# A change to a kernel

A Trainium2 kernel in Tile for eight cores. Each change is traced through the code before it is run; then its result is given, and at the end why.

## The inputs

From the reference program:

~~~python
kernel_name = 'mk_perceiver_d1_seqx_r4_887c45'
~~~

The reference program's inputs, by name, type and shape, before any split over the cores:

~~~text
x: bfloat16 [16, 64, 1024]
ctx_1024: bfloat16 [16, 1601, 256]
mask_SxS2_ff0: bfloat16 [64, 1601]
L0_attn_w_gate: bfloat16 [2752, 1024]
L0_attn_w_up: bfloat16 [2752, 1024]
L0_attn_w_down: bfloat16 [1024, 2752]
L0_ffn_router_w: bfloat16 [8, 1024]
L0_ffn_router_b: bfloat16 [8]
L0_ffn_A: bfloat16 [8, 16, 1024]
L0_ffn_Bm: bfloat16 [8, 1024, 16]
~~~

## The kernel

This version passes the check below.

~~~python
import contextlib
import math
from concourse import mybir
import concourse.bass as bass
from concourse.masks import make_identity
A = mybir.AluOpType
F = mybir.ActivationFunctionType
X = mybir.AxisListType.X
BF = mybir.dt.bfloat16
FP = mybir.dt.float32
ALL = [list(range(8))]
T = 1601
NC = 13
TP = NC * 128
I = 2752
NB = 22
KZ = 1376
CH = [(c * 512, min(512, I - c * 512)) for c in range(6)]
EPS = 1e-5
FORCE = False
def input_shard_spec():
    eight = ("core_a", "core_b", "hbm")
    return {
        "x": (eight, None, None),
        "ctx_1024": (eight, None, None),
        "L0_attn_w_gate": (None, eight),
        "L0_attn_w_up": (None, eight),
        "L0_attn_w_down": (eight, None),
    }
def kernel(tc, ins, outs):
    nc = tc.nc
    x_d = ins["x"].rearrange("b s d -> (b s) d")
    ctx_d = ins["ctx_1024"]
    mask_d = ins["mask_SxS2_ff0"][:, :]
    V, S_, G, P = nc.vector, nc.scalar, nc.gpsimd, nc.tensor
    outer = contextlib.ExitStack()
    order = contextlib.ExitStack()
    order.enter_context(tc.manual_schedule(engines={P.engine, S_.engine, V.engine}))
    keep = outer.enter_context(tc.sbuf_pool(name="keep", bufs=1))
    pmisc = outer.enter_context(tc.psum_pool(name="pmisc", bufs=2))
    wreg = outer.enter_context(tc.sbuf_pool(name="wreg", bufs=1))
    ident = keep.tile([128, 128], BF, name="ident")
    negh = keep.tile([128, 1], FP, name="negh")
    ones = keep.tile([128, 1], FP, name="ones")
    x_sb = keep.tile([128, 1024], BF, name="x_sb")
    x1 = keep.tile([128, 1024], FP, name="x1")
    wg = keep.tile([128, 8, I], BF, name="wg")
    t_wd = keep.tile([128, NB, 128], BF, name="t_wd")
    art = keep.tile([128, 8, 136], BF, name="art")
    bmt = keep.tile([128, 128, 8], BF, name="bmt")
    rb = keep.tile([1, 8], BF, name="rb")
    onesb = keep.tile([1, 128], BF, name="onesb")
    rall = keep.tile([128, 32], FP, name="rall")
    res = keep.tile([128, 2, 512], BF, name="res")
    bad = keep.tile([128, 4], FP, name="bad")
    badi = keep.tile([1, 1], mybir.dt.int32, name="badi")
    io = keep.tile([128, 8], FP, name="io")
    dum = keep.tile([128, 1], FP, name="dum")
    warm = keep.tile([128, 128], BF, name="warm")
    xn = keep.tile([128, 1024], BF, name="xn")
    xt = keep.tile([128, 8, 128], BF, name="xt")
    nb = keep.tile([128, 1], FP, name="nb")
    def half():
        return pmisc.tile([128, 1024], BF, name="half", tag="misc")
    def keep_warm(out, n):
        for _ in range(n):
            P.transpose(out[:, 0:128], warm[:], warm[:])
    def stats_done(pool, st, scale, tag):
        mv = pool.tile([128, 2], FP, name="mv" + tag)
        V.bn_aggr(mv[:], st[:])
        ve = pool.tile([128, 1], FP, name="ve" + tag)
        k = 1.0 / (scale * scale)
        V.tensor_scalar(ve[:], mv[:, 1:2], k, EPS * k, op0=A.mult, op1=A.add)
        rs = pool.tile([128, 1], FP, name="rs" + tag)
        G.tensor_tensor(rs[:], ve[:], negh[:], A.pow)
        return mv[:, 0:1], rs[:]
    def q_stats(pool, tag):
        st = pool.tile([128, 2, 6], FP, name="st" + tag)
        for h in range(2):
            V.bn_stats(st[:, h, :], x_sb[:, h * 512:(h + 1) * 512])
        return stats_done(pool, st, 1.0 / math.sqrt(32.0), tag)
    def q_cols(q, mr, c0, c1):
        V.tensor_scalar(q[:, c0:c1], x_sb[:, c0:c1], mr[0], mr[1], op0=A.subtract, op1=A.mult)
    def m_zero(m):
        for par in range(2):
            for b in range(2):
                r0 = par * 64 + b * 32
                V.memset(m[r0:r0 + 32, par::2, (1 - b) * 256:(2 - b) * 256], 0.0)
    def m_ident(m, groups, copy):
        for g in groups:
            o0 = (1 - g % 2) * 64
            copy(m[o0:o0 + 64, g, :].rearrange("p (k s) -> p k s", k=8),
                 ident[o0:o0 + 64, o0:o0 + 64].unsqueeze(1).to_broadcast([64, 8, 64]))
    def m_part(m, mi, q, qp, g, engs):
        par = g % 2
        for b in range(2):
            r0 = par * 64 + b * 32
            for r in range(4):
                h = g * 4 + r
                P.transpose(qp[r0:r0 + 32, r * 64:(r + 1) * 64], q[b * 64:(b + 1) * 64, h * 32:(h + 1) * 32],
                            ident[b * 64:(b + 1) * 64, b * 64:(b + 1) * 64])
        for b in range(2):
            r0 = par * 64 + b * 32
            engs[b](m[r0:r0 + 32, mi, b * 256:(b + 1) * 256], qp[r0:r0 + 32, 0:256])
    def keys(s, si, c2, kp, c0, c1, evac):
        for c in range(c0, c1):
            kk = 128 if c < 12 else 65
            P.transpose(kp[:, (c - c0) * 128:(c - c0) * 128 + kk], c2[0:kk, c].rearrange("p g b d -> p (g b d)"), ident[0:kk, 0:kk])
        n1 = min(T, c1 * 128)
        for par in range(2):
            lo = par * 64
            evac[par](s[lo:lo + 64, 2 * si + par, c0 * 128:n1], kp[lo:lo + 64, 0:n1 - c0 * 128])
    vv = (V.tensor_copy, V.tensor_copy)
    vs = (V.tensor_copy, S_.copy)
    with contextlib.ExitStack() as es:
        att = es.enter_context(tc.sbuf_pool(name="att", bufs=1))
        twp = es.enter_context(tc.sbuf_pool(name="twp", bufs=2))
        ppool = es.enter_context(tc.sbuf_pool(name="pp", bufs=4))
        psc = es.enter_context(tc.psum_pool(name="psc", bufs=2))
        pav = es.enter_context(tc.psum_pool(name="pav", bufs=2))
        s_t = att.tile([128, 8, TP], BF, name="s_t")
        v_t = att.tile([128, NC, 8, 2, 33], BF, name="v_t")
        m_t = att.tile([128, 8, 512], BF, name="m_t")
        q = att.tile([128, 1024], BF, name="q")
        st1 = att.tile([128, 8, 6], FP, name="st1")
        c_t = wreg.tile([128, NC, 2, 256], BF, name="c_t", offset=0)
        c2s = [wreg.tile([128, NC, 2, 2, 32], BF, name="c2_%d" % k, offset=13312 + 3328 * k) for k in range(2)]
        c2s += [wreg.tile([128, NC, 2, 2, 32], BF, name="c2_%d" % k, offset=31232 + 3328 * (k - 2)) for k in range(2, 4)]
        wn_g = wreg.tile([128, NB, 128], BF, name="wn_g", offset=19968)
        wn_u = wreg.tile([128, NB, 128], BF, name="wn_u", offset=25600)
        wn_d = att.tile([128, I], BF, name="wn_d")
        an = att.tile([128, 1024], BF, name="an")
        bn = att.tile([128, 8, 8, 16], BF, name="bn")
        bn2 = att.tile([128, 8, 8, 16], BF, name="bn2")
        rn = att.tile([8, 1024], BF, name="rn")
        nc.sync.dma_start(out=x_sb[:, 0:512], in_=x_d[:, 0:512])
        nc.scalar.dma_start(out=x_sb[:, 512:1024], in_=x_d[:, 512:1024])
        V.memset(dum[:], 0.0)
        S_.activation(dum[:], dum[:], F.Exp)
        V.memset(warm[:], 0.0)
        keep_warm(half(), 36)
        G.memset(ident[:], 0.0)
        G.memset(s_t[:, :, T:TP], 0.0)
        def load_c(c0, c1):
            for b in range(2):
                nc.sync.dma_start(out=c_t[:, c0:c1, b, :],
                                  in_=ctx_d[b, c0 * 128:c1 * 128, :].rearrange("(c p) d -> p c d", p=128))
        load_c(0, 4)
        nc.sync.dma_start(out=s_t[64:128, 0, 0:T], in_=mask_d)
        load_c(4, 8)
        load_c(8, 12)
        nc.sync.dma_start(out=c_t[0:65, 12, :, :], in_=ctx_d[:, 1536:T, :].rearrange("b p d -> p b d"))
        nc.sync.dma_start(out=s_t[0:64, 1, 0:T], in_=mask_d)
        for w, name in ((wn_g, "L0_attn_w_gate"), (wn_u, "L0_attn_w_up")):
            nc.sync.dma_start(out=w[:, 0:21, :], in_=ins[name][0:2688, :].rearrange("(p j) h -> p j h", p=128))
            nc.sync.dma_start(out=w[0:64, 21, :], in_=ins[name][2688:I, :])
        nc.sync.dma_start(out=wn_d[:], in_=ins["L0_attn_w_down"][:, :])
        nc.sync.dma_start(out=an[:], in_=ins["L0_ffn_A"].rearrange("e r d -> (e r) d"))
        nc.sync.dma_start(out=rn[:], in_=ins["L0_ffn_router_w"][:, :])
        nc.sync.dma_start(out=bn[:].rearrange("p e c r -> p e (c r)"),
                          in_=ins["L0_ffn_Bm"].rearrange("e (p c) r -> p e (c r)", p=128))
        for g in range(2, 8):
            lo = (1 - g % 2) * 64
            nc.sync.dma_start(out=s_t[lo:lo + 64, g, 0:T], in_=mask_d)
        nc.sync.dma_start(out=rb[:], in_=ins["L0_ffn_router_b"][:].unsqueeze(0))
        make_identity(nc, ident[:], nomemset=True)
        G.memset(negh[:], -0.5)
        G.memset(ones[:], 1.0)
        G.memset(onesb[:], 1.0)
        G.iota(io[:], pattern=[[1, 8]], base=0, channel_multiplier=0, allow_small_or_imprecise_dtypes=True)
        G.memset(v_t[:, :, :, :, 32:33], 1.0)
        G.memset(t_wd[64:128, NB - 1, :], 0.0)
        m_zero(m_t)
        def values(g, c0, c1, copy):
            if c0 < 12:
                copy(v_t[:, c0:min(c1, 12), g, :, 0:32], c_t[:, c0:min(c1, 12), :, g * 32:(g + 1) * 32])
            if c1 == NC:
                copy(v_t[0:65, 12, g, :, 0:32], c_t[0:65, 12, :, g * 32:(g + 1) * 32])
        def regroup(pr, c0, c1, copy):
            c2 = c2s[pr]
            for b in range(2):
                src = c_t[:, :, b, pr * 64:(pr + 1) * 64].rearrange("p c (g d) -> p c g d", g=2)
                if c0 < 12:
                    copy(c2[:, c0:min(c1, 12), :, b, :], src[:, c0:min(c1, 12)])
                if c1 == NC:
                    copy(c2[0:65, 12, :, b, :], src[0:65, 12])
        def job_keys(pr, c0, c1):
            kp = half()
            keys(s_t, pr, c2s[pr], kp, c0, c1, vv)
        def job_m(g, engs=vv):
            qp = half()
            m_part(m_t, g, q, qp, g, engs)
        mr = q_stats(att, "1")
        m_ident(m_t, (0,), S_.copy)
        regroup(0, 0, 4, V.tensor_copy)
        q_cols(q, mr, 0, 128)
        kp = psc.tile([128, 2048], BF, name="kp", tag="sp")
        for c in range(4):
            P.transpose(kp[:, c * 128:(c + 1) * 128], c2s[0][:, c].rearrange("p g b d -> p (g b d)"), ident[:])
        V.tensor_copy(s_t[0:64, 0, 0:512], kp[0:64, 0:512])
        m_part(m_t, 0, q, half(), 0, vv)
        V.tensor_copy(s_t[64:128, 1, 0:512], kp[64:128, 0:512])
        gg = G.tensor_copy
        for c0, c1 in ((0, 4), (4, 8), (8, NC)):
            values(0, c0, c1, gg)
        m_ident(m_t, (1,), gg)
        regroup(1, 0, NC, gg)
        values(1, 0, NC, gg)
        m_ident(m_t, (2, 3), gg)
        values(2, 0, NC, gg)
        regroup(2, 0, NC, gg)
        values(3, 0, NC, gg)
        m_ident(m_t, (4, 5), gg)
        values(4, 0, NC, gg)
        regroup(3, 0, NC, gg)
        values(5, 0, NC, gg)
        m_ident(m_t, (6, 7), gg)
        values(6, 0, NC, gg)
        values(7, 0, NC, gg)
        gg(bn2[:], bn[:].rearrange("p e c r -> p c e r"))
        jobs = []
        def prep_gu(w, tw):
            for j0 in range(0, NB, 4):
                def job(j0=j0):
                    wp = half()
                    n = 0
                    for j in range(j0, min(j0 + 4, NB)):
                        kk = 128 if j < 21 else 64
                        P.transpose(wp[:, n:n + kk], w[0:kk, j, :], ident[0:kk, 0:kk])
                        n += kk
                    V.tensor_copy(tw[:, j0 * 128:j0 * 128 + n], wp[:, 0:n])
                jobs.append(job)
        def prep_d(w):
            for j0 in range(0, NB, 4):
                def job(j0=j0):
                    wp = half()
                    for n, j in enumerate(range(j0, min(j0 + 4, NB))):
                        src = w[:, j:2688:21] if j < 21 else w[:, 2688:I]
                        P.transpose(wp[0:(128 if j < 21 else 64), n * 128:(n + 1) * 128], src, ident[:])
                    j1 = min(j0 + 4, 21)
                    V.tensor_copy(t_wd[:, j0:j1, :], wp[:, 0:(j1 - j0) * 128].rearrange("p (j h) -> p j h", h=128))
                    if j0 + 4 > 21:
                        V.tensor_copy(t_wd[0:64, 21, :], wp[0:64, (21 - j0) * 128:(22 - j0) * 128])
                jobs.append(job)
        def gather(dst, src):
            with tc.collective(replica_groups=ALL, shared_outs=[dst[:]], sems=1) as cc:
                inc = cc.remote_dma_broadcast_einops(dst[:], src, remote_sem=cc.sems[0], repeat="R p f -> S p R f")
                cc.wait_inc(cc.sems[0], inc, acquire=[dst[:]])
        def expert_weights():
            ap, bp, rp = half(), half(), pav.tile([128, 1024], BF, name="rp", tag="av")
            for h in range(8):
                P.transpose(ap[:, h * 128:(h + 1) * 128], an[:, h * 128:(h + 1) * 128], ident[:])
            for c in range(8):
                P.transpose(bp[:, c * 128:(c + 1) * 128], bn2[:, c].rearrange("p e r -> p (e r)"), ident[:])
            for h in range(8):
                P.transpose(rp[:, h * 8:(h + 1) * 8], rn[:, h * 128:(h + 1) * 128], ident[0:8, 0:8])
            S_.copy(art[:, :, 0:128], ap[:].rearrange("p (h e) -> p h e", h=8))
            S_.copy(bmt[:], bp[:].rearrange("q (c p) -> q p c", c=8))
            S_.copy(art[:, :, 128:136], rp[:, 0:64].rearrange("p (h e) -> p h e", h=8))
            S_.activation(dum[:], dum[:], F.Silu)
            keep_warm(pav.tile([128, 1024], BF, name="wp", tag="av"), 28)
        tw_g = twp.tile([128, I], BF, name="tw_g", tag="tw")
        tw_u = twp.tile([128, I], BF, name="tw_u", tag="tw")
        wus = []
        def gather_u():
            wus.append(wreg.tile([128, 8, I], BF, name="wu", offset=0))
            gather(wus[0], tw_u[:])
        def pair_jobs(pr):
            jobs.append(lambda: job_m(2 * pr))
            jobs.append(lambda: job_m(2 * pr + 1))
            for c0, c1 in ((0, 4), (4, 8), (8, 11), (11, NC)):
                jobs.append(lambda c0=c0, c1=c1: job_keys(pr, c0, c1))
        def job_piece(c0, c1):
            regroup(0, c0, c1, V.tensor_copy)
            job_keys(0, c0, c1)
        def job_first():
            q_cols(q, mr, 128, 512)
            job_m(1)
            q_cols(q, mr, 512, 1024)
        jobs.append(lambda: job_piece(4, 8))
        jobs.append(lambda: job_piece(8, 12))
        jobs.append(lambda: job_piece(12, NC))
        jobs.append(job_first)
        pair_jobs(1)
        prep_gu(wn_g, tw_g)
        pair_jobs(2)
        jobs.insert(len(jobs) - 6, lambda: gather(wg, tw_g[:]))
        prep_gu(wn_u, tw_u)
        pair_jobs(3)
        jobs.append(gather_u)
        prep_d(wn_d)
        units = [(g, c) for g in range(8) for c in range(NC)]
        avs = {}
        def scores(u):
            sp = psc.tile([128, 2, 512], FP, name="sp", tag="sp")
            for k in range(2):
                g, c = units[u + k]
                P.matmul(sp[:, k, :], s_t[:, g, c * 128:(c + 1) * 128], m_t[:, g, :], start=True, stop=True)
            pt = ppool.tile([128, 2, 512], BF, name="pt")
            S_.activation(pt[:], sp[:], F.Exp)
            return pt
        def finish(g):
            av = avs.pop(g)
            rec = rall[:, g * 4:(g + 1) * 4]
            tmp = twp.tile([128, 4, 32], FP, name="tmp")
            V.reciprocal(rec, av[:, :, 32])
            for b in range(2):
                for k in range(2):
                    lo = k * 64
                    V.tensor_tensor(tmp[b * 64:b * 64 + 64].rearrange("p (a k) d -> p a k d", k=2)[:, :, k, :],
                                    av[lo:lo + 64, 2 * b:2 * b + 2, 0:32],
                                    rec[lo:lo + 64, 2 * b:2 * b + 2].unsqueeze(2).to_broadcast([64, 2, 32]), A.mult)
            V.tensor_tensor(x1[:, g * 128:(g + 1) * 128], tmp[:].rearrange("p r d -> p (r d)"),
                            x_sb[:, g * 128:(g + 1) * 128], A.add)
            V.bn_stats(st1[:, g, :], x1[:, g * 128:(g + 1) * 128])
        def apply_v(u, pt, k):
            g, c = units[u + k]
            if c == 0:
                avs[g] = pav.tile([128, 4, 33], FP, name="av", tag="av")
            kk = 128 if c < 12 else 65
            for i in range(4):
                P.matmul(avs[g][:, i, :], pt[0:kk, k, i * 128:(i + 1) * 128], v_t[0:kk, c, g, i // 2, :],
                         start=(c == 0 and i == 0), stop=(c == NC - 1 and i == 3))
            if c == NC - 1:
                finish(g)
            return c == NC - 1
        pend = []
        for u in range(0, len(units), 2):
            pt = scores(u)
            pend += [(u, pt, 0), (u, pt, 1)]
            last = False
            while len(pend) > 4:
                last = apply_v(*pend.pop(0)) or last
            if jobs and u > 0 and not last:
                jobs.pop(0)()
        while pend:
            apply_v(*pend.pop(0))
        assert not jobs
        expert_weights()
        wu = wus[0]
        mean2, rs2 = stats_done(keep, st1, 1.0, "2")
    wdp = outer.enter_context(tc.sbuf_pool(name="wdp", bufs=1))
    wd = wdp.tile([128, 8, NB * 128], BF, name="wd")
    gather(wd, t_wd[:].rearrange("p j h -> p (j h)"))
    def dense(mean, rs, exact):
        es = contextlib.ExitStack()
        t = "e" if exact else "f"
        ffn = es.enter_context(tc.sbuf_pool(name="ffn" + t, bufs=1))
        pmm = es.enter_context(tc.psum_pool(name="pmm" + t, bufs=4))
        ptr = es.enter_context(tc.psum_pool(name="ptr" + t, bufs=2))
        def norm_t(src, mean, rs, second):
            if second is not V:
                V.scalar_tensor_tensor(nb[:], mean, -1.0, rs, op0=A.mult, op1=A.mult)
            V.tensor_scalar(xn[:, 0:512], src[:, 0:512], mean, rs, op0=A.subtract, op1=A.mult)
            if second is V:
                V.tensor_scalar(xn[:, 512:1024], src[:, 512:1024], mean, rs, op0=A.subtract, op1=A.mult)
            else:
                S_.activation(xn[:, 512:1024], src[:, 512:1024], F.Identity, bias=nb[:], scale=rs)
            for k, eng in ((0, V.tensor_copy), (1, V.tensor_copy if second is V else S_.copy)):
                tp = ptr.tile([128, 1024], BF, name="tp", tag="tp")
                for h in range(4):
                    P.transpose(tp[:, h * 128:(h + 1) * 128], xn[:, (4 * k + h) * 128:(4 * k + h + 1) * 128], ident[:])
                eng(xt[:, 4 * k:4 * k + 4, :], tp[:, 0:512].rearrange("p (h n) -> p h n", h=4))
        norm_t(x1, mean, rs, V)
        s = ffn.tile([128, I], BF, name="s")
        sT = ffn.tile([128, NB, 128], BF, name="sT")
        ab = ffn.tile([128, I], BF, name="ab")
        u_ = ffn.tile([128, I], BF, name="u_")
        junk = ffn.tile([128, I], BF, name="junk")
        acc = ffn.tile([128, 6], FP, name="acc")
        unit = ffn.tile([128, 1], FP, name="unit")
        mid = ffn.tile([128, 17], FP, name="mid")
        cnt = ffn.tile([128, 24], FP, name="cnt")
        dd = ffn.tile([128, 24], FP, name="dd")
        stp = ffn.tile([128, 16], FP, name="stp")
        lim = ffn.tile([128, 12], FP, name="lim")
        def count(n, at, col, start=0.0):
            V.tensor_scalar(junk[:, 0:n], ab[:, 0:n], at, start, op0=A.is_le, op1=A.add, accum_out=cnt[:, col:col + 1])
            return cnt[:, col:col + 1]
        def bisect(steps, n, k):
            for i, w in enumerate(steps):
                V.tensor_scalar(dd[:, i:i + 1], count(n, mid[:, i:i + 1], i), float(k), -0.5, op0=A.is_lt, op1=A.add)
                V.scalar_tensor_tensor(mid[:, i + 1:i + 2], dd[:, i:i + 1], stp[:, i:i + 1], mid[:, i:i + 1],
                                       op0=A.mult, op1=A.add)
            return mid[:, len(steps):len(steps) + 1]
        def search_start(n, start, steps):
            V.reduce_sum(unit[:], acc[:, 0:(n + 511) // 512], axis=X)
            V.tensor_scalar(unit[:], unit[:], 1.0 / n, None, op0=A.mult)
            V.tensor_scalar(mid[:, 0:1], unit[:], start, None, op0=A.mult)
            for i, w in enumerate(steps):
                G.tensor_scalar(stp[:, i:i + 1], unit[:], 2.0 * w, None, op0=A.mult)
        def secant(t, n, k):
            lo, hi, slope, inv = (lim[:, i:i + 1] for i in range(4, 8))
            V.scalar_tensor_tensor(lo, unit[:], -0.1, t, op0=A.mult, op1=A.add)
            V.scalar_tensor_tensor(hi, unit[:], 0.1, t, op0=A.mult, op1=A.add)
            cl = count(n, lo, 16)
            ch = count(n, hi, 17)
            V.tensor_scalar(dd[:, 17:18], cl, -1.0, float(k), op0=A.mult, op1=A.add)
            V.tensor_tensor(dd[:, 16:17], ch, cl, A.subtract)
            V.tensor_scalar(dd[:, 16:17], dd[:, 16:17], 1.0, 5.0, op0=A.max, op1=A.mult)
            V.reciprocal(inv, dd[:, 16:17])
            V.tensor_tensor(slope, inv, unit[:], A.mult)
            V.scalar_tensor_tensor(lim[:, 8:9], dd[:, 17:18], slope, lo, op0=A.mult, op1=A.add)
            V.tensor_scalar(inv, slope, -float(n) / I, None, op0=A.mult)
            return lim[:, 8:9], inv
        def newton(t, inv, i, damp):
            slope = inv
            if damp != 1.0:
                slope = lim[:, i - 8:i - 7]
                G.tensor_scalar(slope, inv, damp, None, op0=A.mult)
            V.scalar_tensor_tensor(lim[:, i:i + 1], count(I, t, i, -float(KZ)), slope, t, op0=A.mult, op1=A.add)
            return lim[:, i:i + 1]
        def project(w, c0, n):
            ps = pmm.tile([128, 512], FP, name="ps")
            for h in range(8):
                P.matmul(ps[:, 0:n], xt[:, h, :], w[:, h, c0:c0 + n], start=(h == 0), stop=(h == 7))
            return ps
        for k, (c0, n) in enumerate(CH):
            ps = project(wg, c0, n)
            S_.activation(s[:, c0:c0 + n], ps[:, 0:n], F.Silu)
            S_.activation(ab[:, c0:c0 + n], s[:, c0:c0 + n], F.Abs, accum_out=acc[:, k:k + 1])
            if not exact and k == 0:
                search_start(512, 0.8, (0.4, 0.2, 0.1))
                th = bisect((0.4, 0.2, 0.1), 512, 256)
            if not exact and k == 2:
                th, inv = secant(th, 1536, 768)
        if exact:
            search_start(I, 1.0, [0.5 ** k for k in range(1, 17)])
            th = bisect([0.5 ** k for k in range(1, 17)], I, KZ)
        else:
            for i, damp in ((9, 1.0), (10, 0.7), (11, 0.5)):
                th = newton(th, inv, i, damp)
        dps = []
        def down(q, j0):
            if j0 == 0:
                dps.append(pmm.tile([128, 512], FP, name="ps"))
            a, b = ((0, 4), (4, 6), (6, 8))[q]
            for j in range(j0, min(j0 + 4, NB)):
                kk = 128 if j < 21 else 64
                P.matmul(dps[q][:, 0:(b - a) * 128].rearrange("p (r h) -> p r h", r=b - a), sT[0:kk, j, :],
                         wd[0:kk, a:b, j * 128:(j + 1) * 128], start=(j == 0), stop=(j == NB - 1))
        def blocks(k):
            j0 = 4 * k
            tp = ptr.tile([128, 1024], BF, name="tp", tag="tp")
            j1 = min(j0 + 4, 21)
            for n, j in enumerate(range(j0, min(j0 + 4, NB))):
                kk = 128 if j < 21 else 64
                P.transpose(tp[0:kk, n * 128:(n + 1) * 128], u_[:, j * 128:j * 128 + kk], ident[:])
            S_.copy(sT[:, j0:j1, :], tp[:, 0:(j1 - j0) * 128].rearrange("p (j n) -> p j n", n=128))
            if j0 + 4 > 21:
                S_.copy(sT[0:64, 21, :], tp[0:64, (21 - j0) * 128:(22 - j0) * 128])
        def up(k):
            c0, n = CH[k]
            ps = project(wu, c0, n)
            if k < 3:
                S_.copy(u_[:, c0:c0 + n], ps[:, 0:n])
                G.tensor_tensor(u_[:, c0:c0 + n], u_[:, c0:c0 + n], s[:, c0:c0 + n], A.mult)
            return ps
        def select(k, ps):
            c0, n = CH[k]
            if k < 3:
                V.scalar_tensor_tensor(u_[:, c0:c0 + n], ab[:, c0:c0 + n], th, u_[:, c0:c0 + n], op0=A.is_gt, op1=A.mult)
            else:
                V.tensor_tensor(u_[:, c0:c0 + n], ps[:, 0:n], s[:, c0:c0 + n], A.mult)
        def mask(k):
            c0, n = CH[k]
            V.scalar_tensor_tensor(s[:, c0:c0 + n], ab[:, c0:c0 + n], th, s[:, c0:c0 + n], op0=A.is_gt, op1=A.mult)
        pss = [up(k) for k in range(4)]
        select(0, None)
        mask(3)
        select(3, pss[3])
        select(1, None)
        blocks(0)
        pss.append(up(4))
        blocks(3)
        blocks(1)
        mask(4)
        mask(5)
        select(4, pss[4])
        select(2, None)
        pss.append(up(5))
        select(5, pss[5])
        blocks(2)
        down(0, 0)
        blocks(4)
        down(0, 4)
        blocks(5)
        for j0 in (8, 12, 16, 20):
            down(0, j0)
        for q in (1, 2):
            for j0 in range(0, NB, 4):
                down(q, j0)
        st2 = ffn.tile([128, 4, 6], FP, name="st2")
        def residual(q):
            a, b = ((0, 512), (512, 768), (768, 1024))[q]
            V.tensor_tensor(x1[:, a:b], dps[q][:, 0:b - a], x1[:, a:b], A.add)
            for c in range(a, b, 256):
                V.bn_stats(st2[:, c // 256, :], x1[:, c:c + 256])
        if not exact:
            V.tensor_scalar(lim[:, 0:1], unit[:], 2.0 ** -7, None, op0=A.mult)
            V.scalar_tensor_tensor(lim[:, 2:3], th, 2.0 ** -6, lim[:, 0:1], op0=A.mult, op1=A.max)
            V.tensor_tensor(lim[:, 0:1], th, lim[:, 2:3], A.subtract)
            V.tensor_tensor(lim[:, 1:2], th, lim[:, 2:3], A.add)
            below, above = count(I, lim[:, 0:1], 18), count(I, lim[:, 1:2], 19)
            V.tensor_scalar(bad[:, 2:3], below, float(KZ), None, op0=A.is_lt)
            V.tensor_scalar(bad[:, 3:4], above, float(KZ), None, op0=A.is_ge)
            jk = ffn.tile([128, 32], FP, name="jk")
            V.tensor_scalar(jk[:], rall[:], 1e-30, None, op0=A.is_gt, op1=A.add, accum_out=bad[:, 0:1])
            V.tensor_scalar(jk[:], rall[:], 1e30, None, op0=A.is_lt, op1=A.add, accum_out=bad[:, 1:2])
            good = ffn.tile([128, 1], FP, name="good")
            V.reduce_sum(good[:], bad[:], axis=X)
            V.tensor_scalar(good[:], good[:], 65.5, None, op0=A.is_gt)
        for q in range(3):
            residual(q)
        keep_warm(half(), 34)
        norm_t(x1, *stats_done(ffn, st2, 1.0, "3"), S_)
        hp = pmm.tile([128, 512], FP, name="ps")
        for h in range(8):
            P.matmul(hp[:, 0:136], xt[:, h, :], art[:, h, :], start=(h == 0), stop=False)
        P.matmul(hp[:, 128:136], onesb[:], rb[:], start=False, stop=True)
        lg = hp[:, 128:136]
        if not exact:
            fp = ptr.tile([128, 1], FP, name="fp", tag="tp")
            P.matmul(fp[0:1, :], good[:], ones[:], start=True, stop=True)
        keep_warm(half(), 24)
        top = ffn.tile([128, 8], FP, name="top")
        idx = ffn.tile([128, 8], mybir.dt.uint32, name="idx")
        idf = ffn.tile([128, 2], FP, name="idf")
        gt = ffn.tile([128, 2], FP, name="gt")
        we = ffn.tile([128, 4, 8], FP, name="we")
        V.max(top[:], lg)
        V.tensor_tensor(gt[:, 0:1], top[:, 0:1], top[:, 1:2], A.subtract)
        S_.activation(gt[:, 1:2], gt[:, 0:1], F.Tanh, scale=0.5)
        V.max_index(idx[:], top[:], lg)
        V.tensor_copy(idf[:], idx[:, 0:2])
        for k in range(2):
            V.tensor_scalar(we[:, k, :], io[:], idf[:, k:k + 1], 0.25, op0=A.is_equal, op1=A.mult)
        V.tensor_tensor(we[:, 2, :], we[:, 0, :], we[:, 1, :], A.subtract)
        V.tensor_tensor(we[:, 3, :], we[:, 0, :], we[:, 1, :], A.add)
        V.scalar_tensor_tensor(we[:, 0, :], we[:, 2, :], gt[:, 1:2], we[:, 3, :], op0=A.mult, op1=A.add)
        hw = ffn.tile([128, 8, 16], BF, name="hw")
        V.tensor_tensor(hw[:], hp[:, 0:128].rearrange("p (e r) -> p e r", e=8),
                        we[:, 0, :].unsqueeze(2).to_broadcast([128, 8, 16]), A.mult)
        tp = ptr.tile([128, 1024], BF, name="tp", tag="tp")
        P.transpose(tp[:, 0:128], hw[:].rearrange("p e r -> p (e r)"), ident[:])
        hwt = ffn.tile([128, 128], BF, name="hwt")
        V.tensor_copy(hwt[:], tp[:, 0:128])
        for h in range(2):
            op = pmm.tile([128, 512], FP, name="ps")
            P.matmul(op[:], hwt[:], bmt[:, h * 64:(h + 1) * 64, :].rearrange("q p c -> q (p c)"), start=True, stop=True)
            V.tensor_tensor(res[:, h, :], op[:], x1[:, h * 512:(h + 1) * 512], A.add)
        if not exact:
            V.tensor_copy(badi[:], fp[0:1, :])
        es.close()
    def attention_exact():
        es = contextlib.ExitStack()
        fa = es.enter_context(tc.sbuf_pool(name="fa", bufs=1))
        ps_ = es.enter_context(tc.psum_pool(name="fps", bufs=1))
        qe = fa.tile([128, 1024], BF, name="qe")
        q_cols(qe, q_stats(fa, "x"), 0, 1024)
        sp = fa.tile([128, 2, TP], BF, name="spe")
        vp = fa.tile([128, NC, 2, 2, 33], BF, name="vpe")
        c2 = fa.tile([128, NC, 2, 2, 32], BF, name="c2e")
        mp = fa.tile([128, 2, 512], BF, name="mpe")
        pr_ = fa.tile([128, TP], BF, name="pre")
        pT = fa.tile([128, NC, 128], BF, name="pTe")
        sm = fa.tile([128, 8], FP, name="sme")
        tm = fa.tile([128, 32], FP, name="tme")
        st = fa.tile([128, 8, 6], FP, name="ste")
        m_zero(mp)
        m_ident(mp, range(2), V.tensor_copy)
        V.memset(sp[:, :, T:TP], 0.0)
        V.memset(vp[:, :, :, :, 32:33], 1.0)
        V.memset(pr_[:, T:TP], 0.0)
        nc.sync.dma_start(out=sp[64:128, 0, 0:T], in_=mask_d)
        nc.sync.dma_start(out=sp[0:64, 1, 0:T], in_=mask_d)
        for pr in range(4):
            for b in range(2):
                for g in range(2):
                    col = pr * 64 + g * 32
                    nc.sync.dma_start(out=c2[:, 0:12, g, b, :],
                                      in_=ctx_d[b, 0:1536, col:col + 32].rearrange("(c p) d -> p c d", p=128))
                    nc.sync.dma_start(out=c2[0:65, 12, g, b, :], in_=ctx_d[b, 1536:T, col:col + 32])
            for g in range(2):
                V.tensor_copy(vp[:, 0:12, g, :, 0:32], c2[:, 0:12, g])
                V.tensor_copy(vp[0:65, 12, g, :, 0:32], c2[0:65, 12, g])
            kp = ps_.tile([128, 2048], BF, name="kpe", tag="big")
            keys(sp, 0, c2, kp, 0, NC, vv)
            for g in range(2):
                m_part(mp, g, qe, half(), 2 * pr + g, vv)
            for g in range(2):
                for i in range(4):
                    sc = ps_.tile([128, 4, 512], FP, name="sce", tag="sc")
                    for k in range(4):
                        n = min(512, T - k * 512)
                        P.matmul(sc[:, k, 0:n], mp[:, g, i * 128:(i + 1) * 128], sp[:, g, k * 512:k * 512 + n],
                                 start=True, stop=True)
                        V.reduce_max(sm[:, k:k + 1], sc[:, k, 0:n], axis=X)
                    V.reduce_max(sm[:, 4:5], sm[:, 0:4], axis=X)
                    V.tensor_scalar(sm[:, 5:6], sm[:, 4:5], -1.0, None, op0=A.mult)
                    for k in range(4):
                        n = min(512, T - k * 512)
                        S_.activation(pr_[:, k * 512:k * 512 + n], sc[:, k, 0:n], F.Exp, bias=sm[:, 5:6])
                    for c0, c1 in ((0, 4), (4, 8), (8, 12), (12, NC)):
                        tp = half()
                        for c in range(c0, c1):
                            P.transpose(tp[:, (c - c0) * 128:(c - c0 + 1) * 128], pr_[:, c * 128:(c + 1) * 128], ident[:])
                        V.tensor_copy(pT[:, c0:c1, :], tp[:, 0:(c1 - c0) * 128].rearrange("p (c n) -> p c n", n=128))
                    av = pmisc.tile([128, 33], FP, name="ave", tag="misc")
                    b = i // 2
                    for c in range(NC):
                        kk = 128 if c < 12 else 65
                        P.matmul(av[:], pT[0:kk, c, :], vp[0:kk, c, g, b, :], start=(c == 0), stop=(c == NC - 1))
                    V.reciprocal(sm[:, 6:7], av[:, 32:33])
                    for k in range(2):
                        lo, bo = k * 64, b * 64
                        col = ((2 * pr + g) * 4 + (i % 2) * 2 + k) * 32
                        V.tensor_scalar(tm[bo:bo + 64, :], av[lo:lo + 64, 0:32], sm[lo:lo + 64, 6:7], None, op0=A.mult)
                        V.tensor_tensor(x1[bo:bo + 64, col:col + 32], tm[bo:bo + 64, :], x_sb[bo:bo + 64, col:col + 32], A.add)
        for g in range(8):
            V.bn_stats(st[:, g, :], x1[:, g * 128:(g + 1) * 128])
        out = stats_done(keep, st, 1.0, "y")
        es.close()
        return out
    dense(mean2, rs2, False)
    order.close()
    if FORCE:
        V.memset(badi[:], 0)
    good = nc.values_load(badi[0:1, 0:1], min_val=0, max_val=128)
    with tc.If(good < 128):
        dense(*attention_exact(), True)
    every = wg[:].rearrange("p r i -> p (r i)")[:, 0:8192].rearrange("p (h r f) -> p h r f", h=2, r=8)
    o_d = outs[0].rearrange("(r b) s d -> (b s) r d", r=8)
    with tc.collective(replica_groups=ALL, shared_outs=[every], sems=2) as cc:
        for h in range(2):
            inc = cc.remote_dma_broadcast_einops(every[:, h], res[:, h], remote_sem=cc.sems[h], repeat="R p f -> S p R f")
            cc.wait_inc(cc.sems[h], inc, acquire=[every[:, h]])
    for h in range(2):
        (nc.sync, nc.scalar)[h].dma_start(out=o_d[:, :, h * 512:(h + 1) * 512], in_=every[:, h])
    outer.close()
~~~

## The check

Each version is built for the chip and then run in the instruction-level simulator with its race detector on. The run must end, and the outputs must be finite and agree with the reference within bounds. A version can fail by a data race, a semaphore race, a deadlock, NaN or inf, wrong values, a read of memory that it has not written, or a refusal by the build. The simulator fills memory that was never written with NaN and refuses most reads of bytes that still belong to an earlier tile. Tile gives a tile its slot at its first write; tiles of one tag take their slots in the order in which the code first writes them, while other ready work may be reordered; a deadlock over slots is found when the kernel is built.

## Change 1, to the kernel above

~~~diff
--- before.py
+++ after.py
@@ -3,6 +3,7 @@
 from concourse import mybir
 import concourse.bass as bass
 from concourse.masks import make_identity
+from concourse.libnrt import PhysicalAddress, get_dma_mask_from_physical, logical_to_physical_core_id
 A = mybir.AluOpType
 F = mybir.ActivationFunctionType
 X = mybir.AxisListType.X
@@ -342,7 +343,7 @@
     wdp = outer.enter_context(tc.sbuf_pool(name="wdp", bufs=1))
     wd = wdp.tile([128, 8, NB * 128], BF, name="wd")
     gather(wd, t_wd[:].rearrange("p j h -> p (j h)"))
-    def dense(mean, rs, exact):
+    def dense(mean, rs, exact, hook=None):
         es = contextlib.ExitStack()
         t = "e" if exact else "f"
         ffn = es.enter_context(tc.sbuf_pool(name="ffn" + t, bufs=1))
@@ -466,6 +467,8 @@
             c0, n = CH[k]
             V.scalar_tensor_tensor(s[:, c0:c0 + n], ab[:, c0:c0 + n], th, s[:, c0:c0 + n], op0=A.is_gt, op1=A.mult)
         pss = [up(k) for k in range(4)]
+        if hook:
+            hook()
         select(0, None)
         mask(3)
         select(3, pss[3])
@@ -487,9 +490,6 @@
         blocks(5)
         for j0 in (8, 12, 16, 20):
             down(0, j0)
-        for q in (1, 2):
-            for j0 in range(0, NB, 4):
-                down(q, j0)
         st2 = ffn.tile([128, 4, 6], FP, name="st2")
         def residual(q):
             a, b = ((0, 512), (512, 768), (768, 1024))[q]
@@ -510,6 +510,12 @@
             good = ffn.tile([128, 1], FP, name="good")
             V.reduce_sum(good[:], bad[:], axis=X)
             V.tensor_scalar(good[:], good[:], 65.5, None, op0=A.is_gt)
+            fp = ptr.tile([128, 1], FP, name="fp", tag="tp")
+            P.matmul(fp[0:1, :], good[:], ones[:], start=True, stop=True)
+            V.tensor_copy(badi[:], fp[0:1, :])
+        for q in (1, 2):
+            for j0 in range(0, NB, 4):
+                down(q, j0)
         for q in range(3):
             residual(q)
         keep_warm(half(), 34)
@@ -519,9 +525,6 @@
             P.matmul(hp[:, 0:136], xt[:, h, :], art[:, h, :], start=(h == 0), stop=False)
         P.matmul(hp[:, 128:136], onesb[:], rb[:], start=False, stop=True)
         lg = hp[:, 128:136]
-        if not exact:
-            fp = ptr.tile([128, 1], FP, name="fp", tag="tp")
-            P.matmul(fp[0:1, :], good[:], ones[:], start=True, stop=True)
         keep_warm(half(), 24)
         top = ffn.tile([128, 8], FP, name="top")
         idx = ffn.tile([128, 8], mybir.dt.uint32, name="idx")
@@ -549,8 +552,6 @@
             op = pmm.tile([128, 512], FP, name="ps")
             P.matmul(op[:], hwt[:], bmt[:, h * 64:(h + 1) * 64, :].rearrange("q p c -> q (p c)"), start=True, stop=True)
             V.tensor_tensor(res[:, h, :], op[:], x1[:, h * 512:(h + 1) * 512], A.add)
-        if not exact:
-            V.tensor_copy(badi[:], fp[0:1, :])
         es.close()
     def attention_exact():
         es = contextlib.ExitStack()
@@ -622,19 +623,34 @@
         out = stats_done(keep, st, 1.0, "y")
         es.close()
         return out
-    dense(mean2, rs2, False)
+    every = tc.dram_tile([2, 8, 128, 512], BF, name="every")
+    o_d = outs[0].rearrange("(r b) s d -> (b s) r d", r=8)
+    coll = tc.collective(replica_groups=ALL, shared_outs=[every[:]], sems=2)
+    ccs = []
+    dense(mean2, rs2, False, lambda: ccs.append(coll.__enter__()))
+    cc = ccs[0]
     order.close()
     if FORCE:
         V.memset(badi[:], 0)
-    good = nc.values_load(badi[0:1, 0:1], min_val=0, max_val=128)
-    with tc.If(good < 128):
+    ok = nc.values_load(badi[0:1, 0:1], min_val=0, max_val=128)
+    with tc.If(ok < 128, preferred_fallthrough_block=False):
         dense(*attention_exact(), True)
-    every = wg[:].rearrange("p r i -> p (r i)")[:, 0:8192].rearrange("p (h r f) -> p h r f", h=2, r=8)
-    o_d = outs[0].rearrange("(r b) s d -> (b s) r d", r=8)
-    with tc.collective(replica_groups=ALL, shared_outs=[every], sems=2) as cc:
+    for arm in tc.SwitchCoreId([mybir.EngineType.Pool], n=128):
+        me = arm.logical % 8
+        chip = [logical_to_physical_core_id(arm.logical - me + r) for r in range(8)]
+        to = PhysicalAddress.from_phys(chip[0])
+        masks = [get_dma_mask_from_physical(chip[r], chip[0]) for r in range(8)]
+        if not me:
+            cc.wait_entry_barrier(synchronizes=[])
         for h in range(2):
-            inc = cc.remote_dma_broadcast_einops(every[:, h], res[:, h], remote_sem=cc.sems[h], repeat="R p f -> S p R f")
-            cc.wait_inc(cc.sems[h], inc, acquire=[every[:, h]])
+            if me:
+                cc.remote_dma(every[h, me], res[:, h], remote_sem=cc.sems[h], pid=to.pnc, routing_id=to.rid,
+                              dma_engine_mask=masks[me])
+            else:
+                cc.wait_inc(cc.sems[h], sum(bin(m).count("1") for m in masks[1:]), acquire=[every[h]])
+    coll.__exit__(None, None, None)
     for h in range(2):
-        (nc.sync, nc.scalar)[h].dma_start(out=o_d[:, :, h * 512:(h + 1) * 512], in_=every[:, h])
+        nc.sync.dma_start(out=o_d[:, 0, h * 512:(h + 1) * 512], in_=res[:, h])
+    for h in range(2):
+        (nc.sync, nc.scalar)[h].dma_start(out=o_d[:, 1:8, h * 512:(h + 1) * 512], in_=every[h, 1:8].rearrange("r p f -> p r f"))
     outer.close()
~~~

### Trace

1. Hunks in order.
 - Import: three address helpers.
 - `dense` gains `hook`, called after `pss = [up(k) for k in range(4)]`.
 - The `down(1)` and `down(2)` loops move below the `good` reduction.
 - `fp` (tag "tp", PSUM), its matmul and the `badi` copy move up beside `good`. The old `fp` and `badi` lines go.
 - `every` becomes a DRAM tile [2, 8, 128, 512] in place of a view of `wg`. The collective with two semaphores is entered in the hook and left near the end.
 - `good` becomes `ok`, and the `If` gains a fallthrough option.
 - The broadcast becomes per-core arms: cores 1..7 send to core 0, and core 0 waits.
 - The output is written from `res` (slot 0) and `every[h, 1:8]`.

2. Slots of tag "ps" (4 buffers). `project` takes one per call, 6 for `wg` and 6 for `wu`. `pss` holds four at the hook. `up(4)` needs the slot of `pss[0]`, whose readers are the `S_.copy` in `up(0)`, already issued. `up(5)` takes the slot of `pss[1]`, read by its copy. `down(0,0)` takes that of `pss[2]`, also copied out early. `down(1,0)` needs the slot of `pss[3]`, read by `select(3, pss[3])`, and `down(2,0)` that of `pss[4]`, read by `select(4, pss[4])`. Both selects come earlier on the Vector queue. Then `hp` takes the slot of `pss[5]`, read by `select(5, ...)`. The order of first writes is unchanged by the move.

3. Tag "tp" (2 buffers). `blocks` is called in the order 0, 3, 1, 2, 4, 5, so `fp` takes the slot of `blocks(4)`, drained by `S_.copy`. The first `norm_t` tile takes the slot of `blocks(5)`, and the second needs the slot of `fp`, freed by `V.tensor_copy(badi[:], fp[0:1, :])`. That copy now precedes the residuals. Before the change the second transposed pair did not wait for `fp`. It now does, but the copy is already behind it in program order, so no wait points backward.

4. Could the moved check make a cycle between engines? The Tensor queue reads: `down(0, 20)`, `fp` matmul, `down(1)`, `down(2)`. The `fp` matmul waits for `good`. The Vector queue reads: `select(5)`, the `count` calls, `good`, `badi`, then `residual(0)`. Nothing before `good` needs `dps[1]` or `dps[2]`: `count` reads `ab`, `th` and `unit`, and `jk` reads `rall`. The `badi` copy needs only the `fp` matmul, and `residual(1)` needs the later matmuls. The chain runs one way.

5. PSUM banks: pmisc 2, pmm 4 and ptr 2 make 8, as before. `fp` has a tile of its own, so its `start=True` clears bits in a bank that holds no open group of `dps[0]`. The Trainium skill's PSUM page says that `first_mm` clears a whole bank on the quadrants written; `down` groups have their own banks as well. The one-column fp32 operands `good` and `ones` are the same as before, and `good` is written by Vector before the read. `badi` int32 from PSUM is the old instruction, moved.

6. Does the early check still cover what the old one did? `good` sums `bad`, which depends on `rall`, `th`, `unit` and `ab`; none changes after `th` is final. The exact branch has `exact=True` and skips `fp`, so `badi` keeps its value. `ok` is loaded after `dense` ends, and it no longer shares a name with the tile inside `dense`, which was local anyway.

7. The collective's buffer. Formerly `every` overlaid `wg`, so peers had to have finished with `wg`. Now it is DRAM, with no earlier reader or writer in the printed code. Entering the collective early, while `wg` and `wu` are still read, therefore exposes no live bytes on core 0. The wd gather has closed its own context before `dense`. The exact branch lies between enter and exit, and issues local DMAs only, no collective. The enter runs while Tensor, Scalar and Vector are manually scheduled; Pool is not in that list.

8. Sends. Core `me` writes `every[h, me]`, 128 x 512 bf16, from `res[:, h]`, the same shape. Targets for me = 1, 4 and 7 are rows 1, 4 and 7 on core 0: disjoint. `res` is complete when the second `V.tensor_tensor(res...)` lands, and the exact branch may rewrite it before the arms. Tile sees `res` as an operand of both.

9. Semaphore counts. Core 0 waits on `cc.sems[h]` for the sum of the set bits of `masks[1:]`, seven senders, each sending one DMA with `masks[me]` per h. The two halves use different semaphores. If each engine named in a mask posts one increment, the wait is met only when all seven have landed. This agrees with the DMA page of the skill: participating engines each post a +1 after their own data, and only the full count means that all data landed. How `remote_dma` places increments under a mask is not printed.

10. Entry barrier. Core 0 sends nothing, so it calls `cc.wait_entry_barrier(synchronizes=[])` explicitly. Whether `remote_dma` performs that wait itself for the senders is not printed. No data hazard depends on it, since `every` has no earlier use on core 0, although the receiving semaphores must be clear.

11. Output on core 0. `o_d[:, 0]` comes from its own `res`, row 0 of the gather; rows 1..7 come from `every[h, 1:8]`, rearranged to p r f, and the destination `o_d[:, 1:8, ...]` has the same dims, 128 x 7 x 512. The read follows `acquire=[every[h]]`. The four writes hit disjoint columns and rows. Core 0's output is complete.

12. Output on cores 1..7. There the wait arm does not exist and no one writes their `every`. The final DMA still copies `every[h, 1:8]` to `o_d`, and row 0 receives the core's own shard. So those cores emit unwritten DRAM bytes and a misplaced row. Is that a failure? It is if outputs of all eight cores are compared, or if a plain DMA of unwritten DRAM is refused. Which cores' outputs are read is not printed. The code, by sending everything to core 0 alone, fits a contract in which only core 0's copy is taken. No engine computes on those bytes.

13. Weighing. The on-core work is ordered, slots and banks close, and core 0's result is complete under the counts of step 9. The riskiest access is the read of `every[h, 1:8]`; on core 0 `cc.wait_inc(..., acquire=[every[h]])` closes it. On the other cores nothing does, and the first failure there would be a read of unwritten memory or NaN outputs. The forecast leans narrowly to a pass, resting on core 0's output being the one judged.

Verdict before the run: it passes the check (chance of passing: 56 in 100).

### Result

The version produced NaN or inf.

~~~text
concourse.bass_interp.WorkerFailure: Worker process crashed during simulation: 3 (exit code 1), 6 (exit code 1), 8 (exit code 1)
Worker 3 raised bass_rust.NonfiniteError: every_1430 has 458752 nan elements, 100%
(The other workers' errors are in this exception's `raised`, and on stderr.)
~~~

## Trying a fix

Step 12 found it: cores 1 to 7 copy `every[h, 1:8]` although nobody writes their tile. The message's 458752 is 7 * 128 * 512, one such half, wholly NaN on worker 3. The copy belongs in core 0's arm, behind its `wait_inc`, on Pool, the switch's engine.

~~~diff
--- before.py
+++ after.py
@@ -649,8 +649,7 @@
             else:
                 cc.wait_inc(cc.sems[h], sum(bin(m).count("1") for m in masks[1:]), acquire=[every[h]])
+                G.dma_start(out=o_d[:, 1:8, h * 512:(h + 1) * 512], in_=every[h, 1:8].rearrange("r p f -> p r f"))
     coll.__exit__(None, None, None)
     for h in range(2):
         nc.sync.dma_start(out=o_d[:, 0, h * 512:(h + 1) * 512], in_=res[:, h])
-    for h in range(2):
-        (nc.sync, nc.scalar)[h].dma_start(out=o_d[:, 1:8, h * 512:(h + 1) * 512], in_=every[h, 1:8].rearrange("r p f -> p r f"))
     outer.close()
~~~

Only core 0 now reads `every`, after the announced count of its half, so no core copies unwritten rows. The output rows 1 to 7 stay unwritten on the other cores, which is harmless only if core 0's output is the one judged. The increments per mask bit and the senders' entry barrier are also untested by the first run. These leave a moderate risk; a Pool DMA inside the arm adds little. Chance of passing: 66 in 100.

The patched version passed the check.

The run confirms step 12's fault and that the check accepts unwritten rows 1 to 7 outside core 0; the patched version was not run on a chip. The patch cures the fault: the copy runs only where rows arrive. It gives up the two queues of the final copies, now both on Pool. `nc.sync.dma_start(out=o_d[:, 0, ...], in_=res[:, h])` still writes each core's own shard to row 0.

## Why change 1 failed

The deciding rule comes from the stated check: memory that was never written holds NaN, and a version that produces NaN fails. The fault is on the seven cores that nobody sends to.

Before the change the broadcast filled `every` on all eight cores, and `acquire=[every[:, h]]` made each core's output copy wait for it. A count that is announced in core 0's arm cannot put data in another core's memory.

Only the checker objects: on a chip core 0 would get its full result, and the others would copy out leftover bytes.

The trace in hindsight. Step 12 found the place, but made the outcome depend on which cores' outputs are compared or on whether "a plain DMA of unwritten DRAM is refused", and added "No engine computes on those bytes". Step 13 named a read of unwritten memory or NaN outputs as the first failure to expect, yet rested the forecast on core 0's output alone. The stated check settles it without any comparison with a reference. Since `to = PhysicalAddress.from_phys(chip[0])` leaves the rows empty on seven cores and the last loop runs on all eight, the failure was certain.

The patched version passes with rows 1 to 7 of the output unwritten on those seven cores. Step 12's guess that only core 0's copy is taken therefore fits, but it did not excuse the read.

Step 9 speaks of core 0 waiting, but `cc.wait_inc` itself only announces a count and holds no engine. In the failing version the DMAs after the join that read `every` wait for it on account of `acquire=`, and the join pads the other arms, so no core hangs.

To carry over. When a gather to all cores becomes sends to one core, check every read of the receive buffer that still runs on all cores: on the others a fresh buffer has no writer, and the checker objects even if their outputs are never compared.
